# A change to a kernel

A Trainium2 kernel in raw Bass for eight cores. Each change is traced through the code before it is run; then its result is given, and at the end why.

## The inputs

From the reference program:

~~~python
kernel_name = 'mk_recurrent_d1_jaxref_1024_9d6f33'
def setup_inputs(seed: int = 0):
    np.random.seed(seed)
    _w = jnp.asarray
    def _L0_attn_setup():
        import jax, jax.numpy as jnp
        import numpy as np
        D_MODEL = 1024
        N_HEADS = 16
        D_K = D_MODEL // N_HEADS
        THETA = 10000.0
        EPS = 1e-08
        def _apply_rope(t):
            s = t.shape[-2]
            pos = jnp.arange(s, dtype=jnp.float32)
            kidx = jnp.arange(D_K // 2, dtype=jnp.float32)
            ang = pos[:, None] / THETA ** (2.0 * kidx / D_K)
            cos, sin = (jnp.cos(ang), jnp.sin(ang))
            x1 = t[..., 0::2]
            x2 = t[..., 1::2]
            r1 = cos * x1 - sin * x2
            r2 = sin * x1 + cos * x2
            return jnp.stack([r1, r2], axis=-1).reshape(t.shape)
        def _my_softmax(x, axis):
            m = jnp.max(x, axis=axis, keepdims=True)
            e = jnp.exp(x - m)
            return e / (jnp.sum(e, axis=axis, keepdims=True) + EPS)
        key = jax.random.key(seed)
        ks = jax.random.split(key, 9)
        B, S = (4, 2048)
        x = jax.random.normal(ks[0], (B, S, D_MODEL), dtype=jnp.float32)
        scale = 0.02
        Wq = jax.random.normal(ks[1], (D_MODEL, D_MODEL), dtype=jnp.float32) * scale
        Wk = jax.random.normal(ks[2], (D_MODEL, D_MODEL), dtype=jnp.float32) * scale
        Wv = jax.random.normal(ks[3], (D_MODEL, D_MODEL), dtype=jnp.float32) * scale
        Wo = jax.random.normal(ks[4], (D_MODEL, D_MODEL), dtype=jnp.float32) * scale
        bq = jax.random.normal(ks[5], (D_MODEL,), dtype=jnp.float32) * scale
        bk = jax.random.normal(ks[6], (D_MODEL,), dtype=jnp.float32) * scale
        bv = jax.random.normal(ks[7], (D_MODEL,), dtype=jnp.float32) * scale
        bo = jax.random.normal(ks[8], (D_MODEL,), dtype=jnp.float32) * scale
        return {'x': x, 'Wq': Wq, 'bq': bq, 'Wk': Wk, 'bk': bk, 'Wv': Wv, 'bv': bv, 'Wo': Wo, 'bo': bo}
    _L0_attn_in = _L0_attn_setup()
    def _L0_ffn_setup():
        import jax, jax.numpy as jnp
        import numpy as np
        DIM = 1024
        HIDDEN = 3072
        SCALE = 1.0 / 127.0
        def _dequant(w_int, dtype):
            return w_int.astype(dtype) * jnp.asarray(SCALE, dtype)
        key = jax.random.key(seed)
        k_x, k_g, k_u, k_d = jax.random.split(key, 4)
        x = jax.random.normal(k_x, (4, 2048, DIM), dtype=jnp.float32)
        w_gate = jax.random.randint(k_g, (HIDDEN, DIM), -127, 128, dtype=jnp.int32)
        w_up = jax.random.randint(k_u, (HIDDEN, DIM), -127, 128, dtype=jnp.int32)
        w_down = jax.random.randint(k_d, (DIM, HIDDEN), -127, 128, dtype=jnp.int32)
        return {'x': x, 'w_gate': w_gate, 'w_up': w_up, 'w_down': w_down}
    _L0_ffn_in = _L0_ffn_setup()
    _d = {
        "L0_attn_x": _L0_attn_in["x"],
        "L0_attn_Wq": _L0_attn_in["Wq"],
        "L0_attn_bq": _L0_attn_in["bq"],
        "L0_attn_Wk": _L0_attn_in["Wk"],
        "L0_attn_bk": _L0_attn_in["bk"],
        "L0_attn_Wv": _L0_attn_in["Wv"],
        "L0_attn_bv": _L0_attn_in["bv"],
        "L0_attn_Wo": _L0_attn_in["Wo"],
        "L0_attn_bo": _L0_attn_in["bo"],
        "L0_ffn_w_gate": _L0_ffn_in["w_gate"],
        "L0_ffn_w_up": _L0_ffn_in["w_up"],
        "L0_ffn_w_down": _L0_ffn_in["w_down"],
    }
    _x0 = _d["L0_attn_x"]
    _d["L0_attn_x"] = jax.random.normal(jax.random.fold_in(jax.random.key(seed), 1), (8, 4096, 1024), dtype=_x0.dtype)
    del _x0
    return _d
~~~

## The kernel

This version passes the check below. Parts that the changes do not touch are left out, as marked.

~~~python
import contextlib
import numpy as np
import ml_dtypes
import concourse.bass as bass
import concourse.mybir as mybir
from concourse.bass_utils import run_bass_kernel_spmd
F32 = mybir.dt.float32
BF16 = mybir.dt.bfloat16
I32 = mybir.dt.int32
AF = mybir.ActivationFunctionType
ALU = mybir.AluOpType
D = 1024
NH = 16
DK = 64
NG = 8
HID = 3072
NHC = HID // 128
NDC = D // 128
NWT = 2 * NHC + 3 * NDC
SWAP = [(i + 16) % 32 for i in range(32)]
def key_tiles(it, i):
    if i < 4 * it:
        return [(i, 512, 0, 0)]
    return {0: [(4 * it, 512, 0, 0)],
            1: [(4 * it + 1, 384, 128, 0), (4 * it + 3, 128, 384, 384)],
            2: [(4 * it + 2, 256, 256, 0)]}[i - 4 * it]
def context_blocks(it):
    if it == 0:
        return [(5, [0, 1, 2])]
    return ([(5, [0, 1, 2, 3])] + [(i + 3, [i, i + 1]) for i in range(4, 4 * it, 2)]
            + [(4 * it + 4, [4 * it, 4 * it + 1, 4 * it + 2])])
class Plan:
    def __init__(self, nIT):
        self.nIT = nIT
        self.steps = [(g, it, i) for g in range(NG) for it in range(nIT) for i in range(4 * it + 3)]
        self.n = len(self.steps)
        self.first = {}
        for s, (g, it, i) in enumerate(self.steps):
            if i == 0:
                self.first[g, it] = s
        self.halves, self.half_at, self.freed, self.group_end, self.end_slot = [], {}, {}, {}, {}
        for g in range(NG):
            for it in range(nIT):
                blocks = context_blocks(it)
                b = self.first[g, it]
                for n, (slot, steps) in enumerate(blocks):
                    for second in range(2):
                        self.half_at.setdefault(b + slot + second, []).append(len(self.halves))
                        self.halves.append(([b + i for i in steps], second, n == 0, n == len(blocks) - 1))
                    for i in steps:
                        self.freed[b + i] = len(self.halves)
                self.group_end[self.group_index(g, it)] = len(self.halves)
                self.end_slot.setdefault(b + slot + 1, []).append(self.group_index(g, it))
        self.last_slot = max(self.half_at)
        self.first_slot = -16
        self._order(nIT)
        self._place(nIT)
    def group_index(self, g, it):
        return g * self.nIT + it
    def _order(self, nIT):
        f = [("T", 0, 0, 0), ("T", 0, 0, 1),
             ("P", 0, 0, 0), ("T", 0, 1, 0), ("V", 0, 0, 0), ("T", 0, 1, 1), ("V", 0, 0, 1),
             ("P", 0, 1, 0), ("V", 0, 1, 0), ("V", 0, 1, 1)]
        for tt in range(2, nIT):
            f += [("T", 0, tt, 0), ("T", 0, tt, 1),
                  ("P", 0, tt, 0), ("V", 0, tt, 0), ("V", 0, tt, 1)]
        for g in range(1, NG):
            for tt in range(nIT):
                f += [("P", g, tt, 0)]
                if g % 2 == 0:
                    f += [("V", g // 2, tt, 0), ("V", g // 2, tt, 1)]
        self.fill = f
        self.at = {k: n for n, k in enumerate(f)}
        self.rope_at = {}
        for n, (kind, g, tt, _) in enumerate(f):
            if kind == "P":
                self.rope_at["Q", g, tt] = len(self.rope_at)
                self.rope_at["K", g, tt] = len(self.rope_at)
    def _place(self, nIT):
        cost = {"T": 16 * 64, "P": 16 * 216, "V": 16 * 108}
        due, early = [], []
        for kind, g, tt, part in self.fill:
            if kind == "V":
                due.append(self.first[2 * g, tt] - 5)
                early.append(self.first[2 * g - 1, 0] + 6 if g > 0 else -99)
            elif kind == "T":
                due.append(self.first[0, tt] - 12)
                early.append(-99)
            else:
                due.append(self.first[g, tt] - 9)
                early.append(self.first[g - 1, 0] if g > 0 else -99)
        run = 1 << 30
        for k in reversed(range(len(due))):
            run = min(run, due[k])
            due[k] = run
        self.fill_units, self.fill_done, self.t_slot = {}, {}, {}
        n = 0
        for s in (-10, -9, -8, -7, -6, -5, -4, -3):
            self._put(n, s)
            n += 1
        pe = {}
        for s, (g, it, i) in enumerate(self.steps):
            ns = sum(w for _, w, _, _ in key_tiles(it, i)) * 216 // 512
            pe[s - 1] = pe.get(s - 1, 0) + ns
        for slot, ks in self.half_at.items():
            for k in ks:
                for p in self.halves[k][0]:
                    _, it, i = self.steps[p]
                    pe[slot] = pe.get(slot, 0) + sum(w for _, w, _, _ in key_tiles(it, i)) * 216 // 512
        done_units = 0
        acc = 0.0
        ended = -9
        for s in range(0, self.n):
            level, need, base, t = 0.0, 0.0, 0.0, s
            for k in range(n, len(self.fill)):
                need += cost[self.fill[k][0]] * ((16 - done_units) / 16 if k == n else 1.0)
                while t <= max(due[k], s):
                    base += pe.get(t, 0)
                    t += 1
                level = max(level, (need + base) / (t - s))
            acc += level - pe.get(s, 0)
            while n < len(self.fill) and acc > 0 and early[n] <= s and (ended < s - 1 or s < due[n] + 2 < 45 and self.fill[n][0] != "T"):
                acc -= cost[self.fill[n][0]] / 16
                done_units += 1
                self.fill_units[s] = self.fill_units.get(s, 0) + 1
                if done_units == 8 and s > 40:
                    break
                if done_units == 16:
                    self.fill_done.setdefault(s, []).append(n)
                    ended = s
                    if self.fill[n][0] == "T":
                        self._tokens(n, s)
                    n, done_units = n + 1, 0
            if n == len(self.fill) or early[n] > s:
                acc = 0.0
            acc = min(max(acc, -800.0), 2400.0)
        assert n == len(self.fill), (n, len(self.fill))
    def _put(self, n, s):
        self.fill_units[s] = 16
        self.fill_done[s] = [n]
        if self.fill[n][0] == "T":
            self._tokens(n, s)
    def _tokens(self, n, s):
        for k in range(2):
            self.t_slot[4 * self.fill[n][2] + 2 * self.fill[n][3] + k] = s
def build_program(S):
    nIT = S // 512
    nRT = S // 128
    nJT = S // 128
    plan = Plan(nIT)
    NSTEP = plan.n
    NGRP = NG * nIT
    NFILL = len(plan.fill)
    NROPE = len(plan.rope_at)
    SLOTS = range(plan.first_slot, plan.last_slot + 4)
    nc = bass.Bass("TRN2", target_bir_lowering=False)
    xin = nc.dram_tensor("x", [S, D], F32, kind="ExternalInput").ap()
    wq_l = nc.dram_tensor("wq_l", [NG, 128, D], F32, kind="ExternalInput").ap()
    wk_l = nc.dram_tensor("wk_l", [NG, 128, D], F32, kind="ExternalInput").ap()
    wv_l = nc.dram_tensor("wv_l", [NG // 2, 128, 2 * D], F32, kind="ExternalInput").ap()
    wo_l = nc.dram_tensor("wo_l", [128, NDC * D], F32, kind="ExternalInput").ap()
    bq_l = nc.dram_tensor("bq_l", [128, NG], F32, kind="ExternalInput").ap()
    bk_l = nc.dram_tensor("bk_l", [128, NG], F32, kind="ExternalInput").ap()
    bo_l = nc.dram_tensor("bo_l", [128, NDC], F32, kind="ExternalInput").ap()
    bv_l = nc.dram_tensor("bv_l", [1, D], F32, kind="ExternalInput").ap()
    ctab_d = nc.dram_tensor("ctab", [128, S], BF16, kind="ExternalInput").ap()
    stab_d = nc.dram_tensor("stab", [128, S], BF16, kind="ExternalInput").ap()
    tri_d = nc.dram_tensor("tri", [128, 256], BF16, kind="ExternalInput").ap()
    id_d = nc.dram_tensor("ident", [128, 128], BF16, kind="ExternalInput").ap()
    wf_l = nc.dram_tensor("wf_l", [NWT, 128, D], I32, kind="ExternalInput").ap()
    wsc = nc.dram_tensor("wsc", [NWT, 128, D], BF16, kind="Internal").ap()
    ctx_d = nc.dram_tensor("ctx_d", [nIT, 128, NG, 512], BF16, kind="Internal").ap()
    out_d = nc.dram_tensor("out", [S, D], F32, kind="ExternalOutput").ap()
    stack = contextlib.ExitStack()
    with stack:
        sb = lambda name, shape, dt: stack.enter_context(nc.sbuf_tensor(name, shape, dt)).ap()
        sem = lambda name: stack.enter_context(nc.semaphore(name))
        xnT = sb("xnT", [128, NDC * S], BF16)
        tabs = sb("tabs", [128, 2 * S], BF16)
        QK = sb("QK", [128, 10 * 512 + 2 * S], BF16)
        VT = sb("VT", [128, 3 * nJT * 192], BF16)
        PR = sb("PR", [128, 8 * 1024], BF16)
# ... lines 183 to 188 left out
        tri = sb("tri_s", [128, 256], BF16)
        idn = sb("id_s", [128, 128], BF16)
        bqs = sb("bqs", [128, NG], F32)
        bks = sb("bks", [128, NG], F32)
        bos = sb("bos", [128, NDC], F32)
        lnst = sb("lnst", [128, 24], F32)
        lnag = sb("lnag", [128, 4 * 2], F32)
        lnlg = sb("lnlg", [128, 4], F32)
        lnsc = sb("lnsc", [128, 4], F32)
        lnbi = sb("lnbi", [128, 4], F32)
        rden = sb("rden", [128, 16], F32)
        epsv = sb("epsv", [128, 1], F32)
        ctab, stab = tabs[:, 0:S], tabs[:, S:2 * S]
        Qs = [QK[:, i * 512:(i + 1) * 512] for i in range(10)]
        Ks = [QK[:, 5120 + i * S:5120 + (i + 1) * S] for i in range(2)]
        Vs = [VT[:, i * nJT * 192:(i + 1) * nJT * 192] for i in range(3)]
        P = [PR[:, i * 1024:(i + 1) * 1024] for i in range(8)]
# ... lines 206 to 210 left out
        xl = ([lnx[:, i * 2048:(i + 1) * 2048].bitcast(F32) for i in range(3)]
              + [Vs[2][:, i * 2048:(i + 1) * 2048].bitcast(F32) for i in range(3)])
        xnb = [lnx[:, 6144 + i * 1024:6144 + (i + 1) * 1024] for i in range(3)]
        UA, UB, TD, RB = [nrm[:, i * 1024:(i + 1) * 1024].bitcast(F32) for i in range(4)]
        cb = [cbs[:, i * 512:(i + 1) * 512] for i in range(2)]
        NW = 9
        W = [lnx[:, i * 1024:(i + 1) * 1024] for i in range(NW)]
# ... lines 218 to 224 left out
        SS = stack.enter_context(nc.psum_tensor("SS", [128, 2048], F32)).ap()
        CC = stack.enter_context(nc.psum_tensor("CC", [128, 1024], F32)).ap()
        FF = stack.enter_context(nc.psum_tensor("FF", [128, 1024], F32)).ap()
        Sl = [SS[:, i * 1024:(i + 1) * 1024] for i in range(2)]
        C = [CC[:, i * 512:(i + 1) * 512] for i in range(2)]
        F = [FF[:, i * 512:(i + 1) * 512] for i in range(2)]
        F_bf = [f.bitcast(BF16) for f in F]
        bank = F + [SS[:, i * 512:(i + 1) * 512] for i in range(4)]
        tpb = [c.bitcast(BF16) for c in C]
        s_id, s_tab, s_small, s_one = sem("s_id"), sem("s_tab"), sem("s_small"), sem("s_one")
        s_wq, s_wk = [sem("s_wq0"), sem("s_wq1")], [sem("s_wk0"), sem("s_wk1")]
        s_wv = sem("s_wv")
        s_x = [sem(f"s_x{i}") for i in range(6)]
        s_bn, s_aggr, s_lnl, s_rstd = sem("s_bn"), sem("s_aggr"), sem("s_lnl"), sem("s_rstd")
        s_nmr, s_xnb = sem("s_nmr"), sem("s_xnb")
        s_fhalf, s_fill, s_fev = sem("s_fhalf"), sem("s_fill"), sem("s_fev")
        s_rsh, s_rcos, s_rsin, s_rope = sem("s_rsh"), sem("s_rcos"), sem("s_rsin"), sem("s_rope")
        s_qk, s_exp, s_mask = sem("s_qk"), sem("s_exp"), sem("s_mask")
# ... lines 243 to 262 left out
        def masks_before(g, it):
            return plan.group_index(g, it) * 3
        with nc.Block() as block:
            @block.gpsimd
            def _(pool):
                pool.dma_start(out=wq_s[0], in_=wq_l[0]).then_inc(s_wq[0], 16)
                pool.dma_start(out=wk_s[0], in_=wk_l[0]).then_inc(s_wk[0], 16)
                pool.memset(epsv, 1e-5).then_inc(s_one, 1)
                pool.dma_start(out=wv_s, in_=wv_l[0]).then_inc(s_wv, 16)
                pool.memset(V4[0][:, :, 1, :], 1.0).then_inc(s_one, 1)
                pool.memset(V4[1][:, :, 1, :], 1.0).then_inc(s_one, 1)
                pool.dma_start(out=wq_s[1], in_=wq_l[1]).then_inc(s_wq[1], 16)
                pool.dma_start(out=wk_s[1], in_=wk_l[1]).then_inc(s_wk[1], 16)
                pool.wait_ge(s_xnb, nRT)
                pool.memset(V4[2][:, :, 1, :], 1.0).then_inc(s_one, 1)
                conv = list(range(NWT))
                for g in range(NG):
# ... lines 280 to 283 left out
                    if g % 2 == 0 and g + 2 < NG:
                        pool.wait_ge(s_fill, 2 * plan.at["V", g // 2, nIT - 1, 1] + 2)
                        pool.dma_start(out=wv_s, in_=wv_l[g // 2 + 1]).then_inc(s_wv, 16)
                    if g + 2 < NG:
                        pool.wait_ge(s_fill, 2 * plan.at["P", g, nIT - 1, 0] + 2)
                        pool.dma_start(out=wq_s[g % 2], in_=wq_l[g + 2]).then_inc(s_wq[g % 2], 16)
                        pool.dma_start(out=wk_s[g % 2], in_=wk_l[g + 2]).then_inc(s_wk[g % 2], 16)
                pool.wait_ge(s_rope, NROPE)
                pool.dma_start(out=wo_s, in_=wo_l).then_inc(s_wo, 16)
                def load_context(t):
                    G = (NG - 1) * nIT + t
                    pool.wait_ge(s_cst[t % 2], 16 * (G // 2 + 1))
                    if t == 0:
                        pool.wait_ge(s_fill, 2 * NFILL)
                    elif t == 1:
                        pool.wait_ge(s_ctx, 2 * plan.group_end[NGRP - 1])
                    else:
                        pool.wait_ge(s_o, NDC * (t - 1))
                    pool.dma_start(out=ctile[t % 2], in_=ctx_d[t].rearrange("p g c -> p (g c)")).then_inc(s_ct[t % 2], 16)
                def load_x(rt):
                    if rt >= 6:
                        pool.wait_ge(s_st[rt % 6], 16 * (rt // 6))
                    pool.dma_start(out=xr[rt % 6], in_=xin[rt * 128:(rt + 1) * 128, :]).then_inc(s_xr[rt % 6], 16)
# ... lines 307 to 321 left out
                for i in range(6):
                    pool.wait_ge(s_st[i], 16 * len(range(i, nRT, 6)))
            @block.sync
            def _(sp):
                def load_x(rt):
                    if rt >= 6:
                        sp.wait_ge(s_xnb, rt - 5)
                    sp.dma_start(out=xl[rt % 6], in_=xin[rt * 128:(rt + 1) * 128, :]).then_inc(s_x[rt % 6], 16)
                def load_weight(n):
                    if n >= NW:
                        sp.wait_ge(s_wdone, n - NW + 1)
                    sp.dma_start(out=W[n % NW], in_=wsc[n % NWT]).then_inc(s_w[n % NW], 16)
                sp.dma_start(out=idn, in_=id_d).then_inc(s_id, 16)
                for rt in range(4):
                    load_x(rt)
                for dst, src in ((tri, tri_d), (bqs, bq_l), (bks, bk_l), (bos, bo_l),
                                 (bvb, bv_l.broadcast_to([128, D]))):
                    sp.dma_start(out=dst, in_=src).then_inc(s_small, 16)
                sp.dma_start(out=ctab, in_=ctab_d).then_inc(s_tab, 16)
                sp.dma_start(out=stab, in_=stab_d).then_inc(s_tab, 16)
                load_x(4)
                load_x(5)
                for s in SLOTS:
                    for n in plan.fill_done.get(s, []):
                        kind, g, tt, half = plan.fill[n]
                        for rt in range(4 * tt + 2 * half + 6, 4 * tt + 2 * half + 8):
                            if kind == "T" and rt < nRT:
                                load_x(rt)
                    for G in plan.end_slot.get(s - 2, []):
                        g, it = divmod(G, nIT)
                        sp.wait_ge(s_cn, 2 * G + 2)
                        sp.dma_start(out=ctx_d[it][:, g, :], in_=cb[G % 2]).then_inc(s_cst[G % 2], 16)
                    if s == NSTEP - 30:
                        sp.wait_ge(s_conv, 16 * NWT)
                        sp.wait_ge(s_fill, 2 * plan.at["T", 0, nIT - 1, 1] + 2)
                        for n in range(NW):
                            load_weight(n)
# ... lines 359 to 361 left out
            def _(pe):
                def half_rows(h, out, w, x, start, stop):
                    r = slice(64 * h, 64 * h + 64)
                    return pe.matmul(out, w[r], x[r], start=start, stop=stop, skip_group_check=True,
                                     tile_position=(64 * h, 0))
                def fill():
                    halves_done = 0
                    for n, (kind, g, tt, half) in enumerate(plan.fill):
                        if n >= 1:
                            pe.wait_ge(s_fev, 2 * n)
                        rt = 4 * tt + 2 * half
                        if kind == "T":
                            for k in range(2):
                                pe.wait_ge(s_xnb, rt + k + 1)
                                for d in range(NDC):
                                    mm = pe.transpose(F_bf[k][:, d * 128:(d + 1) * 128],
                                                      xnb[(rt + k) % 3][:, d * 128:(d + 1) * 128], idn)
                                    if d == NDC - 1:
                                        mm.then_inc(s_fill, 1)
                                    yield
                            continue
                        if g == 0:
                            pe.wait_ge(s_fev, 2 * plan.at["T", 0, tt, 1] + 2)
                        if kind == "V":
                            pe.wait_ge(s_wv, 16 * (g + 1))
                        else:
                            pe.wait_ge(s_wq[g % 2], 16 * (g // 2 + 1))
                            pe.wait_ge(s_wk[g % 2], 16 * (g // 2 + 1))
                        for second in range(2):
                            if second:
                                halves_done += 2
                                pe.wait_ge(s_fhalf, halves_done)
                            for d in range(NDC):
# ... lines 395 to 405 left out
                                if d == NDC - 1:
                                    m0.then_inc(s_fill if second else s_fhalf, 1)
                                    m1.then_inc(s_fill if second else s_fhalf, 1)
                                yield
                pe.wait_ge(s_id, 16)
                filler = fill()
                for s in SLOTS:
                    if 0 <= s + 1 < NSTEP:
                        g, it, i = plan.steps[s + 1]
                        if s + 1 >= 2:
                            pe.wait_ge(s_exp, s)
                        if i == 0:
                            pe.wait_ge(s_rope, plan.rope_at["Q", g, it] + 1)
# ... lines 419 to 433 left out
                    for k in plan.half_at.get(s, []):
                        ps, second, first, last = plan.halves[k]
                        g, it, _ = plan.steps[ps[0]]
                        G = plan.group_index(g, it)
                        if k > 0:
                            pe.wait_ge(s_ctx, 2 * k)
                        pe.wait_ge(s_exp, ps[-1] + 1)
                        if first and not second and G > 0:
                            pe.wait_ge(s_cev, 2 * G)
                        if first and it == 0:
                            pe.wait_ge(s_one, 4 if g == 2 else 3)
                        if last:
                            pe.wait_ge(s_mask, masks_before(g, it) + 3)
                            pe.wait_ge(s_fev, 2 * plan.at["V", g // 2, it, 1] + 2)
                        for p in ps:
                            i = plan.steps[p][2]
                            for j, w, r, off in key_tiles(it, i):
                                for h in range(2):
                                    mm = half_rows(h ^ second, C[h][:, r:r + w],
                                                   Vs[g % 3][:, j * 192 + 64 * h:j * 192 + 64 * h + 128],
                                                   P[p % 8][:, h * 512 + off:h * 512 + off + w],
# ... lines 455 to 457 left out
                def group_bank(n):
                    if n < 2:
                        pe.wait_ge(s_fev, 2 * NFILL)
                    elif n < 6:
                        pe.wait_ge(s_exp, NSTEP)
                    else:
                        t, k = divmod(n - 6, 64)
# ... lines 465 to 473 left out
                def output_transposes(rt):
                    pe.wait_ge(s_prod, NDC * (rt // 4 + 1))
                    if rt >= 2:
                        pe.wait_ge(s_add, rt - 1)
                    else:
                        pe.wait_ge(s_cev, 2 * NGRP)
                    for o in range(NDC):
                        tp = pe.transpose(tpb[rt % 2][:, o * 128:(o + 1) * 128],
                                          prod[:, o * 512 + (rt % 4) * 128:o * 512 + (rt % 4) * 128 + 128], idn)
                    tp.then_inc(s_tp, 1)
# ... lines 484 to 521 left out
            def _(act):
                act.wait_ge(s_one, 1)
                rt_at = {}
                for rt, s in plan.t_slot.items():
                    rt_at.setdefault(s, []).append(rt)
                for s in SLOTS:
                    for rt in rt_at.get(s + 4, []):
                        q = rt % 4
                        act.wait_ge(s_aggr, rt + 1)
                        act.activation(lnlg[:, q:q + 1], lnag[:, 2 * q + 1:2 * q + 2], AF.Ln,
                                       bias=epsv).then_inc(s_lnl, 1)
                        act.wait_ge(s_lnl, rt + 1)
                        act.activation(lnsc[:, q:q + 1], lnlg[:, q:q + 1], AF.Exp, scale=-0.5).then_inc(s_rstd, 1)
                    for rt in rt_at.get(s + 2, []):
                        act.wait_ge(s_nmr, rt + 1)
                        if rt >= 3:
                            act.wait_ge(s_fill, 2 * plan.at["T", 0, (rt - 3) // 4, (rt - 3) % 4 // 2] + (rt - 3) % 2 + 1)
                        act.activation(xnb[rt % 3], xl[rt % 6], AF.Identity, bias=lnbi[:, rt % 4:rt % 4 + 1],
                                       scale=lnsc[:, rt % 4:rt % 4 + 1]).then_inc(s_xnb, 1)
                    if 0 <= s < NSTEP:
                        g, it, i = plan.steps[s]
                        act.wait_ge(s_qk, 2 * s + 2)
                        if s >= 8:
                            act.wait_ge(s_ctx, 2 * plan.freed[s - 8])
                        w = 256 if i == 4 * it + 2 else 512
                        act.activation(P3[s % 8][:, :, 0:w], Sl3[s % 2][:, :, 0:w], AF.Exp,
                                       scale=0.125).then_inc(s_exp, 1)
                for t in range(nIT):
                    for hc in range(NHC):
                        n = NHC * t + hc
                        act.wait_ge(s_wdone, NWT * t + 2 * hc + 1)
                        if n >= 4:
                            act.wait_ge(s_h, n - 3)
                        elif n == 0:
                            act.wait_ge(s_ctx, 2 * plan.group_end[NGRP - 1])
                        act.activation(sgr[n % 4], bank[(64 * t + 2 * hc) % 6], AF.Silu,
                                       scale=1.0 / 127.0).then_inc(s_sg, 1)
                    for oc in range(NDC):
                        n = NDC * t + oc
                        act.wait_ge(s_wdone, NWT * t + 2 * NHC + 3 * oc + 3)
                        if n >= 4:
                            act.wait_ge(s_prod, n - 3)
                        else:
                            act.wait_ge(s_rope, NROPE)
                        act.activation(gdn[n % 4], bank[(64 * t + 49 + 2 * oc) % 6], AF.Silu,
                                       scale=1.0 / (127.0 * 127.0)).then_inc(s_g2, 1)
            @block.vector
            def _(dve):
                rt_at = {}
                for rt, s in plan.t_slot.items():
                    rt_at.setdefault(s, []).append(rt)
                def mask(s):
                    g, it, i = plan.steps[s]
                    p = P3[s % 8]
                    dve.wait_ge(s_exp, s + 1)
                    m = dve.tensor_mul(p[:, :, 0:128], p[:, :, 0:128], tri3)
                    if i == 4 * it + 1:
                        m = dve.tensor_mul(p[:, :, 384:512], p[:, :, 384:512], tri3)
                    m.then_inc(s_mask, 1)
                def context_evict(G):
                    if G > 0:
                        dve.wait_ge(s_cn, 2 * G)
                    for h, u in ((0, UA), (1, UB)):
                        dve.wait_ge(s_ctx, 2 * plan.group_end[G])
                        dve.tensor_copy(u, C[h]).then_inc(s_cev, 1)
                def normalize(G):
                    dve.wait_ge(s_cev, 2 * G + 2)
                    dve.transpose(TD[0:64, :], UA[64:128, :]).then_inc(s_den, 1)
                    dve.transpose(TD[64:128, :], UB[0:64, :]).then_inc(s_den, 1)
                    dve.wait_ge(s_den, 2 * G + 2)
                    dve.reciprocal(rden, TD3[:, :, 0]).then_inc(s_rec, 1)
                    dve.wait_ge(s_rec, G + 1)
                    dve.transpose(RB3, rden.unsqueeze(2).broadcast_to([128, 16, 32])).then_inc(s_rb, 1)
                    dve.wait_ge(s_rb, G + 1)
                    if G >= 2:
                        dve.wait_ge(s_cst[G % 2], 16 * (G // 2))
                    dve.tensor_mul(cb[G % 2][0:64, :], UA[0:64, :], RB[0:64, :]).then_inc(s_cn, 1)
                    dve.tensor_mul(cb[G % 2][64:128, :], UB[64:128, :], RB[64:128, :]).then_inc(s_cn, 1)
                def fill_evict(n):
                    kind, g, tt, half = plan.fill[n]
                    dve.wait_ge(s_fill, 2 * n + 2)
                    if kind == "T":
                        for k in range(2):
                            dve.tensor_copy(xnT4[:, :, 4 * tt + 2 * half + k, :],
                                            F_bf[k].rearrange("p (a c) -> p a c", a=NDC, c=128)).then_inc(s_fev, 1)
                    elif kind == "V":
                        ps = FF.rearrange("p (r z g h c) -> p r z g h c", r=2, z=2, g=2, h=2, c=64)[:, :, 0]
                        for gi in range(2):
                            v = 2 * g + gi
                            if tt == 0 and half == 0 and v >= 3:
                                dve.wait_ge(s_ctx, 2 * plan.group_end[(v - 2) * nIT - 1])
                            bias = bvb[:, v * 128:(v + 1) * 128].rearrange("p (h c) -> p h c", h=2, c=64)
                            dve.tensor_add(V4[v % 3][:, 4 * tt + 2 * half:4 * tt + 2 * half + 2, 0:3:2, :],
                                           ps[:, :, gi, :, :],
                                           bias.unsqueeze(1).broadcast_to([128, 2, 2, 64])).then_inc(s_fev, 1)
                    else:
                        for k, (what, bias) in enumerate((("Q", bqs), ("K", bks))):
                            m = plan.rope_at[what, g, tt]
                            if m >= 2:
                                dve.wait_ge(s_rope, m - 1)
                            dve.tensor_scalar(qe[m % 2], F[k], bias[:, g:g + 1], None, ALU.add).then_inc(s_fev, 1)
                def rope(what, n):
                    _, g, tt, _ = plan.fill[n]
                    m = plan.rope_at[what, g, tt]
                    cols = slice(tt * 512, tt * 512 + 512)
                    if what == "Q":
                        G = plan.group_index(g, tt)
                        dst = Qs[G % 10]
                        if G >= 10:
                            og, ot = divmod(G - 10, nIT)
                            dve.wait_ge(s_qk, 2 * (plan.first[og, ot] + 4 * ot + 3))
                    else:
                        dst = Ks[g % 2][:, cols]
                        if g >= 2:
                            dve.wait_ge(s_qk, 2 * plan.first[g - 1, 0])
                    dve.wait_ge(s_fev, 2 * n + (1 if what == "Q" else 2))
                    dve.stream_shuffle(qs[m % 2], qe[m % 2], SWAP).then_inc(s_rsh, 1)
                    dve.tensor_mul(dst, qe[m % 2], ctab[:, cols]).then_inc(s_rcos, 1)
                    dve.wait_ge(s_rsh, m + 1)
                    dve.tensor_mul(qs[m % 2], qs[m % 2], stab[:, cols]).then_inc(s_rsin, 1)
                    dve.wait_ge(s_rcos, m + 1)
                    dve.wait_ge(s_rsin, m + 1)
                    dve.tensor_add(dst, dst, qs[m % 2]).then_inc(s_rope, 1)
                def ln_stats(rt):
                    q = rt % 4
                    st = lnst[:, 12 * (rt % 2):12 * (rt % 2) + 12]
                    dve.wait_ge(s_x[rt % 6], 16 * (rt // 6 + 1))
                    dve.bn_stats(st[:, 0:6], xl[rt % 6][:, 0:512]).then_inc(s_bn, 1)
                    dve.bn_stats(st[:, 6:12], xl[rt % 6][:, 512:1024]).then_inc(s_bn, 1)
                    dve.wait_ge(s_bn, 2 * rt + 2)
                    dve.bn_aggr(lnag[:, 2 * q:2 * q + 2], st).then_inc(s_aggr, 1)
                def ln_shift(rt):
                    q = rt % 4
                    dve.wait_ge(s_rstd, rt + 1)
                    dve.scalar_tensor_tensor(lnbi[:, q:q + 1], lnag[:, 2 * q:2 * q + 1], -1.0, lnsc[:, q:q + 1],
                                             ALU.mult, ALU.mult).then_inc(s_nmr, 1)
                for s in SLOTS:
                    if 0 <= s < NSTEP and plan.steps[s][2] >= 4 * plan.steps[s][1]:
                        mask(s)
                    for G in plan.end_slot.get(s, []):
                        context_evict(G)
                    for n in plan.fill_done.get(s, []):
                        if n == plan.at["P", 0, 0, 0]:
                            dve.wait_ge(s_small, 80)
                            dve.wait_ge(s_one, 3)
                        fill_evict(n)
                    for rt in rt_at.get(s + 3, []):
                        ln_shift(rt)
                    for rt in rt_at.get(s + 5, []):
                        ln_stats(rt)
                    for n in plan.fill_done.get(s - 1, []):
                        if plan.fill[n][0] == "P":
                            if n == plan.at["P", 0, 0, 0]:
                                dve.wait_ge(s_tab, 32)
                            rope("Q", n)
                    for n in plan.fill_done.get(s - 2, []):
                        if plan.fill[n][0] == "P":
                            rope("K", n)
                    for G in plan.end_slot.get(s - 1, []):
                        normalize(G)
                def output_add(rt):
                    dve.wait_ge(s_tp, rt + 1)
                    dve.wait_ge(s_xr[rt % 6], 16 * (rt // 6 + 1))
                    dve.tensor_add(xr[rt % 6], xr[rt % 6], tpb[rt % 2]).then_inc(s_add, 1)
# ... lines 686 to 706 left out
def _perm():
    idx = np.zeros(D, dtype=np.int64)
    for h in range(NH):
        for r in range(DK):
            idx[h * DK + r] = h * DK + 2 * (16 * (r // 32) + r % 16) + (r % 32) // 16
    return idx
# ... lines 713 to 719 left out
    def lay(w, n, width):
        return np.ascontiguousarray(
            w.reshape(n, width, NDC, 128).transpose(0, 3, 2, 1)).reshape(n, 128, NDC * width)
# ... lines 723 to 739 left out
    sp = np.sin(ang).T.astype(np.float32)
# ... lines 741 to 748 left out
def kernel(L0_attn_x, L0_attn_Wq, L0_attn_bq, L0_attn_Wk, L0_attn_bk, L0_attn_Wv,
           L0_attn_bv, L0_attn_Wo, L0_attn_bo, L0_ffn_w_gate, L0_ffn_w_up,
           L0_ffn_w_down):
    x = np.asarray(L0_attn_x, dtype=np.float32)
    Bn, S, _ = x.shape
    shared = _host_prep(S, L0_attn_Wq, L0_attn_bq, L0_attn_Wk, L0_attn_bk,
                        L0_attn_Wv, L0_attn_bv, L0_attn_Wo, L0_attn_bo,
                        L0_ffn_w_gate, L0_ffn_w_up, L0_ffn_w_down)
    nc = build_program(S)
    in_maps = [dict(shared, x=np.ascontiguousarray(x[b])) for b in range(Bn)]
    res = run_bass_kernel_spmd(nc, in_maps, core_ids=list(range(Bn)))
    return np.stack([res.results[b]["out"] for b in range(Bn)], 0)
~~~

## The check

Each version is built for the chip and then run in the instruction-level simulator with its race detector on. The run must end, and the outputs must be finite and agree with the reference within bounds. A version can fail by a data race, a semaphore race, a deadlock, NaN or inf, wrong values, a read of memory that it has not written, or a refusal by the build. The simulator fills memory that was never written with NaN and refuses most reads of bytes that still belong to an earlier tile.

## Change 1, to the kernel above

~~~diff
--- before.py
+++ after.py
@@ -52,9 +52,10 @@
                 self.group_end[self.group_index(g, it)] = len(self.halves)
                 self.end_slot.setdefault(b + slot + 1, []).append(self.group_index(g, it))
         self.last_slot = max(self.half_at)
-        self.first_slot = -16
+        self.first_slot = -18
         self._order(nIT)
         self._place(nIT)
+        self._vector_jobs(nIT)
     def group_index(self, g, it):
         return g * self.nIT + it
     def _order(self, nIT):
@@ -87,7 +88,7 @@
                 due.append(self.first[0, tt] - 12)
                 early.append(-99)
             else:
-                due.append(self.first[g, tt] - 9)
+                due.append(self.first[g, tt] - (9 if (g, tt) < (0, 4) else 14))
                 early.append(self.first[g - 1, 0] if g > 0 else -99)
         run = 1 << 30
         for k in reversed(range(len(due))):
@@ -119,7 +120,7 @@
                     t += 1
                 level = max(level, (need + base) / (t - s))
             acc += level - pe.get(s, 0)
-            while n < len(self.fill) and acc > 0 and early[n] <= s and (ended < s - 1 or s < due[n] + 2 < 45 and self.fill[n][0] != "T"):
+            while n < len(self.fill) and acc > 0 and early[n] <= s and (ended < s - (2 if s > 45 else 1) or s < due[n] + 2 < 45 and self.fill[n][0] != "T"):
                 acc -= cost[self.fill[n][0]] / 16
                 done_units += 1
                 self.fill_units[s] = self.fill_units.get(s, 0) + 1
@@ -135,6 +136,52 @@
                 acc = 0.0
             acc = min(max(acc, -800.0), 2400.0)
         assert n == len(self.fill), (n, len(self.fill))
+    def _vector_jobs(self, nIT):
+        cost = {"Q": [700, 420, 420, 530], "N": [710, 710, 360, 815, 860, 690]}
+        cost["K"] = cost["Q"]
+        arrive, must = [], []
+        for s, l in self.fill_done.items():
+            for n in l:
+                kind, g, tt, _ = self.fill[n]
+                if kind == "P":
+                    nxt = [k for k in range(n + 1, len(self.fill)) if self.fill[k][0] == "P"]
+                    end = min([q - 1 for q, d in self.fill_done.items() if nxt and nxt[0] in d]
+                              + [self.first[g, tt] - 2])
+                    arrive += [(s + 1, 0, n, "Q", end), (s + 1, 0, n, "K", end)]
+        ends = {G: s for s, l in self.end_slot.items() for G in l}
+        for G, s in ends.items():
+            arrive.append((s + 1, 1, G, "N", ends.get(G + 1, 1 << 30) - 1))
+        arrive.sort(key=lambda a: (a[0], a[1], a[2], a[3] != "Q"))
+        self.jobs = [(kind, n) for _, _, n, kind, _ in arrive]
+        self.jobs_ops, self.norm_slot = {}, {}
+        fixed = {}
+        for s, l in self.fill_done.items():
+            for n in l:
+                fixed[s] = fixed.get(s, 0) + {"T": 1400, "P": 1500, "V": 840}[self.fill[n][0]]
+        for rt, s in self.t_slot.items():
+            fixed[s - 8] = fixed.get(s - 8, 0) + 1600
+            fixed[s - 4] = fixed.get(s - 4, 0) + 150
+        for s in ends.values():
+            fixed[s] = fixed.get(s, 0) + 1400
+        for s, (g, it, i) in enumerate(self.steps):
+            if i >= 4 * it:
+                fixed[s] = fixed.get(s, 0) + 300
+        k, op, credit = 0, 0, 0.0
+        for s in range(self.first_slot, self.last_slot + 12):
+            credit = min(credit + 1000 - fixed.get(s, 0), 600)
+            urgent = max([q for q in range(k, len(arrive)) if arrive[q][4] <= s and arrive[q][0] <= s], default=-1)
+            while k < len(arrive) and arrive[k][0] <= s and (credit > 0 or k <= urgent):
+                credit -= cost[arrive[k][3]][op]
+                self.jobs_ops[s] = self.jobs_ops.get(s, 0) + 1
+                op += 1
+                if op == len(cost[arrive[k][3]]):
+                    if arrive[k][3] == "N":
+                        self.norm_slot[arrive[k][2]] = s
+                    k, op = k + 1, 0
+        assert k == len(arrive), (k, len(arrive))
+        self.store_at = {}
+        for G, s in self.norm_slot.items():
+            self.store_at.setdefault(s + 1, []).append(G)
     def _put(self, n, s):
         self.fill_units[s] = 16
         self.fill_done[s] = [n]
@@ -152,7 +199,7 @@
     NGRP = NG * nIT
     NFILL = len(plan.fill)
     NROPE = len(plan.rope_at)
-    SLOTS = range(plan.first_slot, plan.last_slot + 4)
+    SLOTS = range(plan.first_slot, plan.last_slot + 14)
     nc = bass.Bass("TRN2", target_bir_lowering=False)
     xin = nc.dram_tensor("x", [S, D], F32, kind="ExternalInput").ap()
     wq_l = nc.dram_tensor("wq_l", [NG, 128, D], F32, kind="ExternalInput").ap()
@@ -231,7 +278,8 @@
         F_bf = [f.bitcast(BF16) for f in F]
         bank = F + [SS[:, i * 512:(i + 1) * 512] for i in range(4)]
         tpb = [c.bitcast(BF16) for c in C]
-        s_id, s_tab, s_small, s_one = sem("s_id"), sem("s_tab"), sem("s_small"), sem("s_one")
+        s_id, s_tab, s_tab2 = sem("s_id"), sem("s_tab"), sem("s_tab2")
+        s_small, s_one = sem("s_small"), sem("s_one")
         s_wq, s_wk = [sem("s_wq0"), sem("s_wq1")], [sem("s_wk0"), sem("s_wk1")]
         s_wv = sem("s_wv")
         s_x = [sem(f"s_x{i}") for i in range(6)]
@@ -271,6 +319,7 @@
                 pool.dma_start(out=wv_s, in_=wv_l[0]).then_inc(s_wv, 16)
                 pool.memset(V4[0][:, :, 1, :], 1.0).then_inc(s_one, 1)
                 pool.memset(V4[1][:, :, 1, :], 1.0).then_inc(s_one, 1)
+                pool.wait_ge(s_exp, 4)
                 pool.dma_start(out=wq_s[1], in_=wq_l[1]).then_inc(s_wq[1], 16)
                 pool.dma_start(out=wk_s[1], in_=wk_l[1]).then_inc(s_wk[1], 16)
                 pool.wait_ge(s_xnb, nRT)
@@ -337,17 +386,19 @@
                 for dst, src in ((tri, tri_d), (bqs, bq_l), (bks, bk_l), (bos, bo_l),
                                  (bvb, bv_l.broadcast_to([128, D]))):
                     sp.dma_start(out=dst, in_=src).then_inc(s_small, 16)
-                sp.dma_start(out=ctab, in_=ctab_d).then_inc(s_tab, 16)
-                sp.dma_start(out=stab, in_=stab_d).then_inc(s_tab, 16)
+                for dst, src in ((ctab, ctab_d), (stab, stab_d)):
+                    sp.dma_start(out=dst[:, 0:1024], in_=src[:, 0:1024]).then_inc(s_tab, 16)
                 load_x(4)
                 load_x(5)
+                for dst, src in ((ctab, ctab_d), (stab, stab_d)):
+                    sp.dma_start(out=dst[:, 1024:S], in_=src[:, 1024:S]).then_inc(s_tab2, 16)
                 for s in SLOTS:
                     for n in plan.fill_done.get(s, []):
                         kind, g, tt, half = plan.fill[n]
                         for rt in range(4 * tt + 2 * half + 6, 4 * tt + 2 * half + 8):
                             if kind == "T" and rt < nRT:
                                 load_x(rt)
-                    for G in plan.end_slot.get(s - 2, []):
+                    for G in plan.store_at.get(s, []):
                         g, it = divmod(G, nIT)
                         sp.wait_ge(s_cn, 2 * G + 2)
                         sp.dma_start(out=ctx_d[it][:, g, :], in_=cb[G % 2]).then_inc(s_cst[G % 2], 16)
@@ -380,11 +431,11 @@
                                         mm.then_inc(s_fill, 1)
                                     yield
                             continue
-                        if g == 0:
+                        if g == 0 and kind == "P":
                             pe.wait_ge(s_fev, 2 * plan.at["T", 0, tt, 1] + 2)
-                        if kind == "V":
+                        if kind == "V" and tt == 0 and half == 0:
                             pe.wait_ge(s_wv, 16 * (g + 1))
-                        else:
+                        if kind == "P" and tt == 0:
                             pe.wait_ge(s_wq[g % 2], 16 * (g // 2 + 1))
                             pe.wait_ge(s_wk[g % 2], 16 * (g // 2 + 1))
                         for second in range(2):
@@ -437,14 +488,16 @@
                         G = plan.group_index(g, it)
                         if k > 0:
                             pe.wait_ge(s_ctx, 2 * k)
-                        pe.wait_ge(s_exp, ps[-1] + 1)
-                        if first and not second and G > 0:
+                        if not second and not last:
+                            pe.wait_ge(s_exp, ps[-1] + 1)
+                        if not second and first and G > 0:
                             pe.wait_ge(s_cev, 2 * G)
-                        if first and it == 0:
+                        if not second and first and it == 0 and g in (0, 2):
                             pe.wait_ge(s_one, 4 if g == 2 else 3)
-                        if last:
+                        if not second and last:
                             pe.wait_ge(s_mask, masks_before(g, it) + 3)
-                            pe.wait_ge(s_fev, 2 * plan.at["V", g // 2, it, 1] + 2)
+                            if g % 2 == 0:
+                                pe.wait_ge(s_fev, 2 * plan.at["V", g // 2, it, 1] + 2)
                         for p in ps:
                             i = plan.steps[p][2]
                             for j, w, r, off in key_tiles(it, i):
@@ -525,7 +578,7 @@
                 for rt, s in plan.t_slot.items():
                     rt_at.setdefault(s, []).append(rt)
                 for s in SLOTS:
-                    for rt in rt_at.get(s + 4, []):
+                    for rt in rt_at.get(s + 5, []):
                         q = rt % 4
                         act.wait_ge(s_aggr, rt + 1)
                         act.activation(lnlg[:, q:q + 1], lnag[:, 2 * q + 1:2 * q + 2], AF.Ln,
@@ -541,7 +594,7 @@
                     if 0 <= s < NSTEP:
                         g, it, i = plan.steps[s]
                         act.wait_ge(s_qk, 2 * s + 2)
-                        if s >= 8:
+                        if s >= 8 and (s == 8 or plan.freed[s - 8] > plan.freed[s - 9]):
                             act.wait_ge(s_ctx, 2 * plan.freed[s - 8])
                         w = 256 if i == 4 * it + 2 else 512
                         act.activation(P3[s % 8][:, :, 0:w], Sl3[s % 2][:, :, 0:w], AF.Exp,
@@ -587,16 +640,22 @@
                 def normalize(G):
                     dve.wait_ge(s_cev, 2 * G + 2)
                     dve.transpose(TD[0:64, :], UA[64:128, :]).then_inc(s_den, 1)
+                    yield
                     dve.transpose(TD[64:128, :], UB[0:64, :]).then_inc(s_den, 1)
+                    yield
                     dve.wait_ge(s_den, 2 * G + 2)
                     dve.reciprocal(rden, TD3[:, :, 0]).then_inc(s_rec, 1)
+                    yield
                     dve.wait_ge(s_rec, G + 1)
                     dve.transpose(RB3, rden.unsqueeze(2).broadcast_to([128, 16, 32])).then_inc(s_rb, 1)
+                    yield
                     dve.wait_ge(s_rb, G + 1)
                     if G >= 2:
                         dve.wait_ge(s_cst[G % 2], 16 * (G // 2))
                     dve.tensor_mul(cb[G % 2][0:64, :], UA[0:64, :], RB[0:64, :]).then_inc(s_cn, 1)
+                    yield
                     dve.tensor_mul(cb[G % 2][64:128, :], UB[64:128, :], RB[64:128, :]).then_inc(s_cn, 1)
+                    yield
                 def fill_evict(n):
                     kind, g, tt, half = plan.fill[n]
                     dve.wait_ge(s_fill, 2 * n + 2)
@@ -636,12 +695,21 @@
                             dve.wait_ge(s_qk, 2 * plan.first[g - 1, 0])
                     dve.wait_ge(s_fev, 2 * n + (1 if what == "Q" else 2))
                     dve.stream_shuffle(qs[m % 2], qe[m % 2], SWAP).then_inc(s_rsh, 1)
+                    yield
+                    if g == 0 and tt in (0, 2):
+                        dve.wait_ge(s_tab2 if tt else s_tab, 32)
                     dve.tensor_mul(dst, qe[m % 2], ctab[:, cols]).then_inc(s_rcos, 1)
+                    yield
                     dve.wait_ge(s_rsh, m + 1)
                     dve.tensor_mul(qs[m % 2], qs[m % 2], stab[:, cols]).then_inc(s_rsin, 1)
+                    yield
                     dve.wait_ge(s_rcos, m + 1)
                     dve.wait_ge(s_rsin, m + 1)
                     dve.tensor_add(dst, dst, qs[m % 2]).then_inc(s_rope, 1)
+                    yield
+                def jobs():
+                    for kind, n in plan.jobs:
+                        yield from normalize(n) if kind == "N" else rope(kind, n)
                 def ln_stats(rt):
                     q = rt % 4
                     st = lnst[:, 12 * (rt % 2):12 * (rt % 2) + 12]
@@ -655,30 +723,23 @@
                     dve.wait_ge(s_rstd, rt + 1)
                     dve.scalar_tensor_tensor(lnbi[:, q:q + 1], lnag[:, 2 * q:2 * q + 1], -1.0, lnsc[:, q:q + 1],
                                              ALU.mult, ALU.mult).then_inc(s_nmr, 1)
+                job = jobs()
                 for s in SLOTS:
-                    if 0 <= s < NSTEP and plan.steps[s][2] >= 4 * plan.steps[s][1]:
-                        mask(s)
-                    for G in plan.end_slot.get(s, []):
-                        context_evict(G)
+                    for rt in rt_at.get(s + 4, []):
+                        ln_shift(rt)
                     for n in plan.fill_done.get(s, []):
                         if n == plan.at["P", 0, 0, 0]:
                             dve.wait_ge(s_small, 80)
                             dve.wait_ge(s_one, 3)
                         fill_evict(n)
-                    for rt in rt_at.get(s + 3, []):
-                        ln_shift(rt)
-                    for rt in rt_at.get(s + 5, []):
+                    for rt in rt_at.get(s + 8, []):
                         ln_stats(rt)
-                    for n in plan.fill_done.get(s - 1, []):
-                        if plan.fill[n][0] == "P":
-                            if n == plan.at["P", 0, 0, 0]:
-                                dve.wait_ge(s_tab, 32)
-                            rope("Q", n)
-                    for n in plan.fill_done.get(s - 2, []):
-                        if plan.fill[n][0] == "P":
-                            rope("K", n)
-                    for G in plan.end_slot.get(s - 1, []):
-                        normalize(G)
+                    for _ in range(plan.jobs_ops.get(s, 0)):
+                        next(job)
+                    if 0 <= s < NSTEP and plan.steps[s][2] >= 4 * plan.steps[s][1]:
+                        mask(s)
+                    for G in plan.end_slot.get(s, []):
+                        context_evict(G)
                 def output_add(rt):
                     dve.wait_ge(s_tp, rt + 1)
                     dve.wait_ge(s_xr[rt % 6], 16 * (rt // 6 + 1))
~~~

### Trace

1. Hunks in order.
 - Plan: `first_slot` goes from -16 to -18. `_vector_jobs` is new and yields `jobs`, `jobs_ops`, `norm_slot` and `store_at`. The "P" due moves from 9 to 14 slots for later groups. Fill spacing widens past slot 45.
 - SLOTS grows to `last_slot + 14`.
 - Semaphore `s_tab2` is new. The tables load in two column ranges.
 - Pool waits `s_exp` 4 before the second wq/wk load.
 - SP stores context from `store_at`.
 - PE: fewer waits on `s_fev`, `s_wv`, `s_wq`, `s_wk`, `s_exp`, `s_one` and `s_mask`.
 - ACT: Ln/Exp move from `s + 4` to `s + 5`. The `s_ctx` wait before the exponential is issued only when its value rises.
 - DVE: `normalize` and `rope` become generators. `ln_shift` moves from `s + 3` to `s + 4`, and `ln_stats` from `s + 5` to `s + 8`. `mask` and `context_evict` go to the end of the slot.

2. PE waits. Does `if not second and not last: pe.wait_ge(s_exp, ps[-1] + 1)` leave a last block unordered after its exponentials? A last block is steps 4it to 4it+2. It waits `s_mask` at `masks_before + 3`, and each mask itself waits `s_exp, s + 1`. Second halves follow first halves on PE's own queue. Closed.

3. The V wait. `if g % 2 == 0` skips odd g. The V fill for `g // 2` writes both v = 2(g//2) and v + 1, and group g-1 already waited for both `s_fev` counts at every `it`. Closed. The `s_one` wait at g = 0 asks for 3, which covers V4[0] and V4[1]; g = 2 asks for 4. Closed.

4. Fill waits. V with g = 0 loses its wait on T's eviction, but `pe.wait_ge(s_fev, 2 * n)` at each fill already covers every earlier fill, T(0, tt, 1) included. The weight waits at tt = 0 hold for the later tt of the same g, since PE met them earlier. Closed.

5. ACT's `s_ctx` wait. `freed` does not decrease with the step, because blocks run in step order. A wait skipped on an equal value was met by the previous step on the same queue, and s = 8 is always waited. Closed.

6. Tables. tt 0 and 1 use columns 0 to 1023, and tt ≥ 2 use 1024 to S. The first reader of each range waits 32 on its own semaphore: two DMAs at 16 each. Rope tt = 0 and tt = 2 come first in job order. Closed.

7. Vector jobs. `context_evict(G)` waits `s_cn, 2 * G`, so `normalize(G-1)` must already be issued on DVE. Its deadline is `ends.get(G + 1) - 1`, and jobs past the deadline are forced. Ends lie at least four slots apart: from (g-1, 7) at first+33 to (g, 0) at first+37. For ropes, the next "P" eviction waits `s_rope, m - 1`. "P" fills at g = 0 have T fills between them, and later ones are spaced by `ended`, so the arrival precedes the next "P" eviction. The last store slot is at most last_slot+12, inside SLOTS. Closed as far as it can be followed by hand.

8. Now the layer-norm pipeline's timing. `_place` puts fills 0 to 7 at slots -10 to -3. The order is T(0,0), T(0,1), P, T(1,0), V, T(1,1), V, P. So `t_slot` is -10 for row tiles 0 and 1, -9 for 2 and 3, -7 for 4 and 5, and -5 for 6 and 7.

9. DVE order with the new offsets: stats at t-8, shift at t-4, shift first within a slot.
 - slot -18: stats 0, 1
 - slot -17: stats 2, 3
 - slot -15: stats 4, 5
 - slot -14: shift 0, 1
 - slot -13: shift 2, 3, then stats 6, 7

 The first stats slot equals `first_slot`, so none is dropped.

10. `lnag` has four entries: `q = rt % 4`, `lnag = sb("lnag", [128, 4 * 2], F32)`. Does stats(4) overwrite entry 0 before its readers finish? `dve.bn_aggr(lnag[:, 2 * q:2 * q + 2], st)` for rt = 4 writes columns 0 and 1 in slot -15. `ln_shift(0)` reads column 0 in slot -14, after it in DVE's own program. The mean of tile 4 therefore stands in for that of tile 0 whatever the timing. Before the change, stats(4) sat at -12 and shift(0) at -13, in the right order.

11. Is the cross-engine read ordered? ACT's Ln for rt = 0 reads `lnag[:, 1:2]` after `act.wait_ge(s_aggr, 1)`. The DVE write by stats(4) waits only for `s_x[4]` at 16 and `s_bn` at 10. `load_x(4)` on SP waits for nothing from ACT, because rt < 6. DVE's first wait on ACT is `s_rstd` inside `ln_shift(0)`, which now comes later. Nothing orders ACT's read of column 1 against DVE's write of it. The Trainium skill's overview page says engines run in parallel and synchronize only through semaphores. This is an unordered pair on the same bytes.

12. The same shift on ACT. Ln/Exp(4) falls in slot -7-5 = -12, and the xnb activation of tile 0 in slot -10-2 = -12. Within a slot the Ln/Exp loop comes first, so `lnsc[:, 0:1]` holds tile 4's rstd when `xnb[0]` is written from tile 0. Exp(4) waits `s_aggr` 5 and `s_lnl` 5, and neither implies that DVE's `ln_shift(0)`, which reads `lnsc[:, 0:1]`, has run, because stats(4) now precedes that shift. That is a second unordered pair, DVE read against ACT write. Before the change, Exp(4) was in slot -11, after xnb(0).

13. Could this hang first? shift(0) needs `s_rstd` 1, xnb(0) needs `s_nmr` 1, and Exp(4) needs `s_aggr` 5, already issued. No cycle. Later T fills stand further apart (P and two V fills between pairs), so the damage sits in the first tiles.

14. Weighing. The certain fault is the four-deep statistics ring: tiles 4 and 5 overtake tiles 0 and 1 in `lnag` and `lnsc`. It gives wrong statistics for tiles 0 and 1, but the race is met first, at the very start: DVE's `bn_aggr(4)` against ACT's Ln(0), with no wait between them on any schedule. The forecast is a data race, with wrong values behind it.

Verdict before the run: it fails with a data race (chance of passing: 3 in 100).

### Result

The version failed with a data race.

~~~text
RaceCondition: Single-core race (core 0)
WRITE(lnag) without proper synchronization with prior op READ(lnag) which is Activation instruction #1, but this WRITE is only synchronized with Activation instructions through #0.
Prior Instruction I-22570 : ACT Activation out=[dt.float32@lnlg_set:[[4, 128], [1, 1]]] in=[dt.float32@lnag_set+1:[[8, 128], [1, 1]], dt.float32@epsv_set:[[1, 128], [1, 1]], 1, 0] func=ActivationFunctionType.Ln  update:S[s_lnl]++1
Current Instruction I-26210 : DVE BNStatsAggregate out=[dt.float32@lnag_set:[[8, 128], [1, 2]]] in=[dt.float32@lnst_set:[[24, 128], [1, 12]]]  update:S[s_aggr]++1
~~~

## Trying a fix

Step 11 found it: the WRITE is tile 4's BNStatsAggregate into entry 0 of lnag_set, and the READ, Activation #1, is tile 0's Ln at lnag_set+1, with DVE synchronized only through #0. Eight-entry rings cure this and step 12's lnsc clash while keeping the new offsets.

~~~diff
--- before.py
+++ after.py
@@ -240,8 +240,8 @@
         bos = sb("bos", [128, NDC], F32)
         lnst = sb("lnst", [128, 24], F32)
-        lnag = sb("lnag", [128, 4 * 2], F32)
-        lnlg = sb("lnlg", [128, 4], F32)
-        lnsc = sb("lnsc", [128, 4], F32)
-        lnbi = sb("lnbi", [128, 4], F32)
+        lnag = sb("lnag", [128, 8 * 2], F32)
+        lnlg = sb("lnlg", [128, 8], F32)
+        lnsc = sb("lnsc", [128, 8], F32)
+        lnbi = sb("lnbi", [128, 8], F32)
         rden = sb("rden", [128, 16], F32)
         epsv = sb("epsv", [128, 1], F32)
@@ -580,5 +580,5 @@
                 for s in SLOTS:
                     for rt in rt_at.get(s + 5, []):
-                        q = rt % 4
+                        q = rt % 8
                         act.wait_ge(s_aggr, rt + 1)
                         act.activation(lnlg[:, q:q + 1], lnag[:, 2 * q + 1:2 * q + 2], AF.Ln,
@@ -590,6 +590,6 @@
                         if rt >= 3:
                             act.wait_ge(s_fill, 2 * plan.at["T", 0, (rt - 3) // 4, (rt - 3) % 4 // 2] + (rt - 3) % 2 + 1)
-                        act.activation(xnb[rt % 3], xl[rt % 6], AF.Identity, bias=lnbi[:, rt % 4:rt % 4 + 1],
-                                       scale=lnsc[:, rt % 4:rt % 4 + 1]).then_inc(s_xnb, 1)
+                        act.activation(xnb[rt % 3], xl[rt % 6], AF.Identity, bias=lnbi[:, rt % 8:rt % 8 + 1],
+                                       scale=lnsc[:, rt % 8:rt % 8 + 1]).then_inc(s_xnb, 1)
                     if 0 <= s < NSTEP:
                         g, it, i = plan.steps[s]
@@ -712,5 +712,5 @@
                         yield from normalize(n) if kind == "N" else rope(kind, n)
                 def ln_stats(rt):
-                    q = rt % 4
+                    q = rt % 8
                     st = lnst[:, 12 * (rt % 2):12 * (rt % 2) + 12]
                     dve.wait_ge(s_x[rt % 6], 16 * (rt // 6 + 1))
@@ -720,5 +720,5 @@
                     dve.bn_aggr(lnag[:, 2 * q:2 * q + 2], st).then_inc(s_aggr, 1)
                 def ln_shift(rt):
-                    q = rt % 4
+                    q = rt % 8
                     dve.wait_ge(s_rstd, rt + 1)
                     dve.scalar_tensor_tensor(lnbi[:, q:q + 1], lnag[:, 2 * q:2 * q + 1], -1.0, lnsc[:, q:q + 1],
~~~

Tiles eight apart have T slots at least eight apart, so stats(rt + 8) follows shift(rt), whose s_rstd wait covers the Ln. Exp(rt + 8) follows xnb(rt) and, through s_aggr, shift(rt); its s_rstd then orders the lnbi write. The rings add 80 bytes per partition, which probably fit although left-out allocations hide the total. The larger risk is a second fault in the job schedule or the thinned waits, which the early race would have hidden. Chance of passing: 82 in 100.

The patched version passed the check.

The run confirms that the eight-entry rings remove the reported race, that nothing else the check reports hid behind it, and that the 80 bytes fit, which the forecast could only call probable; the patched version was not run on a chip. It cures the fault: reuse now comes eight tiles later, after every reader, with no wait added and all new offsets kept. It gives up only that space. No run tested the `lnsc`, `lnbi` or `lnlg` rings alone.

## Why change 1 failed

The rule is that a ring entry may be rewritten only when the write is ordered after the entry's last readers. For a reader on another engine that takes a semaphore wait, direct or through a chain, since the Trainium skill's overview page says engines synchronize only through semaphores. Before the change that wait was the one on `s_rstd` in shift(0): it came ahead of stats(4) in DVE's order, and ACT raises that count only after Ln(0).

A chip would be harmed: the code puts tile 4's mean over tile 0's before shift(0) in DVE's own order (not run on a chip).

The trace in hindsight. The forecast of the trace was right. Steps 9 to 11 decided it: stats(4) in slot -15, shift(0) in slot -14, and no DVE wait on ACT ahead of stats(4).
Step 13 holds: from tt = 2 the two T fills of one tt are adjacent in the list, and P and two V fills separate one such pair from the next. Step 1 is too narrow in "for later groups": `(g, tt) < (0, 4)` also moves the due slot for tt 4 to 7 of group 0.
Step 12's `lnsc` pair is not reported; the patched version removes it too. Step 7 closed partly by hand estimate; the patch leaves those generators alone, and the patched version passes. Whether the values came out wrong was not run.

To carry over. When a change moves a producer stage further ahead of its consumer in a software pipeline, compare the new distance in tiles with the depth of every ring between them, and check which wait used to order the reuse.
